# A change to a kernel

A Trainium2 kernel in raw Bass. Each change is traced through the code before it is run; then its result is given, and at the end why.

## The inputs

The reference program's inputs, by name, type and shape:

~~~text
L0_attn_x: float32 [1, 1024, 512]
L0_attn_wq_a: float32 [128, 512]
L0_attn_q_a_ln_w: float32 [128]
L0_attn_wq_b: float32 [4096, 128]
L0_attn_wkv_a: float32 [96, 512]
L0_attn_kv_a_ln_w: float32 [32]
L0_attn_wkv_b: float32 [6144, 32]
L0_attn_wo: float32 [512, 4096]
L0_ffn_gate_w: int32 [1376, 512]
L0_ffn_gate_s: float32 [1]
L0_ffn_up_w: int32 [1376, 512]
L0_ffn_up_s: float32 [1]
L0_ffn_down_w: int32 [512, 1376]
L0_ffn_down_s: float32 [1]
L0_c: float32 [1, 512]
L0_wmod: float32 [512, 3072]
~~~

## The kernel

This version passes the check below. Parts that the changes do not touch are left out, as marked.

~~~python
import concourse.bass as bass
from concourse import mybir
from concourse.alu_op_type import AluOpType as ALU
from contextlib import ExitStack
import math
import numpy as np
F32 = mybir.dt.float32
F32R = mybir.dt.float32r
BF16 = mybir.dt.bfloat16
I32 = mybir.dt.int32
ACT = mybir.ActivationFunctionType
AX = mybir.AxisListType
P = 128
S, D, H = 1024, 512, 32
R, L, HALF = 128, 32, 32
NOPE, VD = 64, 128
I = 1376
G, HG = 8, 4
KR = 2 * HALF + L
MASK_ROWS = P - KR - 1
KD = D // P
NS = S // P
QB = 512
NQB = S // QB
NC, IT = I // P, I % P
NCH = NC + 1
EPS_RMS, EPS_LN = 1e-6, 1e-5
FLOOR = 0.25
MASKED = -1e30
STEPS = [(qb, kt) for qb in range(NQB) for kt in range((qb + 1) * QB // P)]
NSTEP = len(STEPS)
ADDS = [s for s in range(NSTEP) if STEPS[s][1] > 0]
NADD = len(ADDS)
ROWS = R + KR + 2 * HALF
KV = R + 2 * HALF
COLUMN_PARTS, ROW_PARTS = [1, 0, 4, 3], [2, 5]
PARTS = [(qt, kt) for qt in range(NS) for kt in range(qt + 1)]
HANDED = (1,)
def is_diagonal(k):
    return PARTS[k][0] == PARTS[k][1]
def mask_levels():
    sizes = [4] * (MASK_ROWS - 3) + [5] * 3
    starts = [sum(sizes[:n]) for n in range(len(sizes))]
    assert sum(sizes) == P - 1
    return list(zip(starts, sizes))
def mask_rows():
    k = np.zeros((2, L, P), np.float32)
    q = np.zeros((2, L, P), np.float32)
    for n, (start, size) in enumerate(mask_levels()):
        hide, keep, near = (20, 32, 4) if size == 4 else (16, 23, 0)
        row, at = 1 + n, 0
        for i in range(size):
            if i > 0:
                at += hide + (keep if i % 2 == 0 else near)
            q[0, row, start + i] = -2.0 ** (hide - at)
            if i % 2 == 0:
                q[1, row, start + i] = -2.0 ** (hide - at)
            else:
                k[0, row, start + 1 + i:] = 2.0 ** at
            k[1, row, start + 1 + i:] = 2.0 ** at
    k[1, 0] = 1.0
    return np.concatenate([k, q]).transpose(1, 0, 2)
def softmax_scale():
    m = 0.1 * math.log(128.0) + 1.0
    return (NOPE + 2 * HALF) ** -0.5 * m * m
def width(s):
    qb, kt = STEPS[s]
    return min(QB, (qb + 1) * QB - kt * P)
def add_is_narrow(s):
    return width(s) <= 2 * P
def units_of(s):
    return width(s) // P
def first_tile(s):
    return (STEPS[s][0] + 1) * QB // P - units_of(s)
ORDER = sorted(range(NSTEP), key=lambda s: (STEPS[s][0], min(s, max(n for n in range(NSTEP) if STEPS[n][0] == STEPS[s][0]) - 1),
                                            units_of(s)))
EXPS = [(s, i, min(2, units_of(s) - i)) for s in ORDER for i in range(0, units_of(s), 2)]
NEXP = len(EXPS)
FIRST_EXP = [min(e for e in range(NEXP) if EXPS[e][0] == s) for s in range(NSTEP)]
LAST_EXP = [max(e for e in range(NEXP) if EXPS[e][0] == s) for s in range(NSTEP)]
DIAGONALS = [s for s in range(NSTEP) if first_tile(s) == STEPS[s][1]]
UNITS = [(s, i) for s in ORDER for i in range(units_of(s))]
NUNIT = len(UNITS)
LATE_VALUES = LATE_SUMS = (NSTEP - 2, NSTEP - 1)
WIDE_ADDS = [s for s in ADDS if not add_is_narrow(s)]
NARROW_ADDS = [s for s in ADDS if add_is_narrow(s)]
SHARED = [(s, s + 1) if units_of(s) == 2 else (s,) for s in ADDS if units_of(s) > 1]
SLOTS = 3
def slot_uses():
    uses, last, turn = {}, {}, 0
    for w in range(G):
        for n, steps in enumerate(SHARED):
            slot = turn % SLOTS if w < G - 1 else n % 2
            turn += 1
            column = 0
            for s in steps:
                uses[w, s] = (slot, column, last.get(slot))
                column += width(s)
            last[slot] = (w, steps[-1])
    return uses
USES = slot_uses()
def blocks_of(qb):
    return (qb + 1) * QB // P
class Signals:
    def __init__(self, sem):
        self.c, self.crow, self.small, self.rope, self.tables, self.wa = (
            sem("c_loaded"), sem("c_rows_loaded"), sem("small_loaded"), sem("rope_loaded"), sem("tables_loaded"), sem("wa_loaded"))
        self.x = [sem(f"x_tile{st}") for st in range(NS)]
        self.wm = [sem(f"wmod{n}_loaded") for n in range(6)]
        self.w, self.xr, self.wv = sem("weights_loaded"), sem("x_reloaded"), sem("wv_loaded")
        self.wo = [sem("wo_even_loaded"), sem("wo_odd_loaded")]
        self.const, self.one, self.silu, self.silur, self.scb = (
            sem("constants"), sem("bias_row"), sem("silu_c"), sem("silu_rows"), sem("scb"))
        self.lnq, self.bias = sem("lnq_scaled"), sem("projection_bias")
        self.m, self.mc, self.tw = sem("bias_products"), sem("mod_columns"), sem("shift_twice")
        self.mv, self.sq, self.rs, self.xn = sem("moments"), sem("roots"), sem("rstd"), sem("x_normal")
        self.wah, self.wal = sem("wa_high"), sem("wa_low")
        self.tr, self.hi, self.lo = sem("h_turned"), sem("h_high"), sem("h_low")
        self.pj, self.ss, self.rt, self.inv = sem("projected"), sem("squares"), sem("rms_roots"), sem("rms_inverse")
        self.rk, self.vr = sem("key_products"), sem("values_kept")
        self.cr, self.kr, self.t2 = sem("latents_read"), sem("key_made"), sem("latents_turned")
        self.qh, self.ql = sem("latents_high"), sem("latents_low")
        self.wf, self.wh, self.wl = sem("w_folded"), sem("w_high"), sem("w_low")
        self.side, self.free = sem("side_filled"), [sem(f"bank{b}_free") for b in RINGS[1]]
        self.rp = sem("rotary_products")
        self.re, self.th, self.lh, self.tl = sem("rotated"), sem("rot_high"), sem("latent_high"), sem("rot_low")
        self.q = [[sem(f"q_half{hf}_sent{h}") for h in range(HG)] for hf in range(2)]
        self.qr = [sem("first_rests0_sent"), sem("first_rests1_sent")]
        self.nm, self.nd = sem("maxima_joined"), sem("maxima_sent")
        self.gp, self.gcp = sem("gate_products"), sem("gates_copied")
        self.mask = sem("more_constants")
        self.mr, self.mm, self.mk, self.mq = (
            sem("mask_rows_loaded"), sem("mask_rows_made"), sem("mask_rows_even_sent"),
            [sem("mask_rows_odd_high_sent"), sem("mask_rows_odd_low_sent")])
        self.sc, self.p, self.pv = sem("scores"), sem("weights"), sem("values")
        self.ad = sem("added")
        self.o, self.rd, self.no = sem("values_copied"), sem("sums_inverted"), sem("values_normal")
        self.mh, self.gt = sem("fold_high"), sem("gate_floor")
        self.ah, self.al, self.y, self.yr, self.yg = (
            sem("attn_high"), sem("attn_low"), sem("products"), sem("products_gated"), sem("residual"))
        self.mv2, self.sq2, self.rs2, self.xn2 = sem("moments2"), sem("roots2"), sem("rstd2"), sem("x_normal2")
        self.tr2, self.full2, self.hi2, self.lo2 = sem("h2_turned"), sem("h2_full"), sem("h2_high"), sem("h2_low")
        self.fw = [sem("gates_even_loaded"), sem("gates_odd_loaded")]
        self.fd = [sem("down_even_loaded"), sem("down_odd_loaded")]
        self.fh, self.fl, self.fdh, self.fdl = sem("ffn_high"), sem("ffn_low"), sem("down_high"), sem("down_low")
        self.fg, self.fu, self.fsg, self.fhid = sem("gate"), sem("up"), sem("silu_gate"), sem("hidden")
        self.hh, self.hl = sem("hidden_high"), sem("hidden_low")
        self.y2, self.yr2, self.ot = sem("down"), sem("down_gated"), sem("out_tile")
        self.oh = sem("out_half")
        self.st = [sem("stored_even"), sem("stored_odd")]
class Memory:
    def __init__(self, nc):
        self.nc = nc
        self.at = 16512
        take = self.take
        self.ident = take("ident", [P, P])
        self.ones = take("ones", [P, L])
        self.gate_a = take("gate_a", [P, D])
        self.gate_b = take("gate_b", [P, D])
        self.lnq = take("lnq", [P, 1])
        self.cT = take("cT", [P, KD])
        self.silu_c = take("silu_c", [P, KD])
        self.ffn_s = take("ffn_s", [P, 3])
        self.mod_col = take("mod_col", [P, 4, KD])
        self.eps = take("eps", [P, 2])
        self.stats = take("stats", [P, NS, 6])
        self.shift = take("shift", [P, NS])
        self.mv = take("mv", [P, NS, 2])
        self.rstd = take("rstd", [P, NS])
        queries = self.at
        self.Q = take("Q", [P, 2, 2, NQB, HG, QB], F32R)
        self.TQ = take("TQ", [P, 3, 2, S], F32R)
        wide = self.at
        self.wide = take("wide", [P, NC, S])
        rest = self.at
        self.KH = take("KH", [P, S], F32R)
        self.KL = take("KL", [P, S], F32R)
        self.V = take("V", [P, NS, L])
        late = self.at
        self.QNH = take("QNH", [P, S], F32R)
        self.QNL = take("QNL", [P, S], F32R)
        self.sin = take("sin", [P, S])
        self.cos = take("cos", [P, S])
        big = self.at
        self.PR = take("PR", [P, 3, HG, QB])
        self.RD = take("RD", [P, QB])
        self.inverse = take("inverse", [P, QB // L])
        rotated = self.at
        self.RT = take("RT", [P, 4, 512])
        self.MX = take("MX", [P, NS, 2, HG, NS // 2, P // L])
        loaded = self.at
        self.WP = take("WP", [P, 2 * P])
        self.WN = take("WN", [P, HG // 2, R])
        self.WK = take("WK", [P, HG // 2, 2 * L])
        self.WF = take("WF", [P, 3 * P])
        self.WH = take("WH", [P, 3 * P], F32R)
        self.WL = take("WL", [P, 3 * P], F32R)
        self.at = max(self.at, loaded + 4 * 4 * D)
        folded_end = self.at
        self.NM = take("NM", [P, L], F32R)
        self.identb = take("identb", [P, P], BF16)
        self.c_rows = take("c_rows", [P, D])
        self.NMj = take("NMj", [P, 2, HG, NS // 2, P // L])
        self.at = wide
        self.WA = take("WA", [P, KD, ROWS])
        self.WAH = take("WAH", [P, KD, ROWS], F32R)
        self.WAL = take("WAL", [P, KD, ROWS], F32R)
        self.bias = take("bias", [P, ROWS], F32R)
        self.oner = take("oner", [P, P], F32R)
        self.twice = take("twice", [P, KD, P])
        self.rope_k = take("rope_k", [P, NS, 2, 2 * HALF])
        self.lnkv = take("lnkv", [P, L])
        self.squares = take("squares", [P, 2, R + L])
        self.ms = take("ms", [P, 2, 2])
        self.rms = take("rms", [P, 2, 2])
        self.qn = take("qn", [P, 2, R])
        self.rot = take("rot", [P, 2, 2, 2 * HALF])
        self.key = take("key", [P, 2, KR])
        low_early = take("low_early", [P, NS // 2, KD, P], F32R)
        self.mask_raw = take("mask_raw", [P, 2 * 2, P])
        self.mask_made = take("mask_made", [P, 2 * 2, P], F32R)
        assert self.at <= rest
        self.at = big + 4 * 2 * HG * QB
        low_late = take("low_late", [P, NS // 2, KD, P], F32R)
        self.hL = [low_early[:, st] for st in range(NS // 2)] + [low_late[:, st] for st in range(NS // 2)]
        self.at = queries + 4 * 2 * S * HG
        self.x = take("x_in", [P, NS, D])
        self.hH = take("hH", [P, NS, KD, P], F32R)
        assert self.at <= queries + 4 * 4 * S * HG
        self.at = late
        late_mod = [take(f"late_mod{n}", [P, KD, D]) for n in range(2)]
        assert self.at <= big
        self.at = loaded
        self.WVF = take("WV", [P, 2 * D])
        self.floor = take("floor", [P, 2, D])
        assert self.at <= folded_end
        self.at = late
        self.WI = take("WI", [P, 2, 2, KD, P], I32)
        self.DI = take("DI", [P, 2, D], I32)
        self.at = rotated
        self.AH = take("AH", [P, 2, G, P], F32R)
        self.AL = take("AL", [P, 2, G, P], F32R)
        assert self.at <= folded_end
        self.at = big
        self.Y = take("Y", [P, 2, D])
        self.xn2 = take("xn2", [P, 2, D])
        self.full2 = take("full2", [P, 2, KD, P])
        self.at = big
        self.DH = take("DH", [P, NCH, D], F32R)
        self.DL = take("DL", [P, NCH, D], F32R)
        self.at = rest
        self.Y2 = take("Y2", [P, 2, D])
        self.OT = take("OT", [P, 2, D])
        assert self.at <= late
        self.x1 = self.TQ[:, 0:2].bitcast(F32).rearrange("p b l (n d) -> p (b l n) d", d=D)
        self.wo_slot = self.TQ[:, 2].bitcast(F32)
        self.MH = self.Q[:, 0, 0].rearrange("p f h q -> p (f h) q")
        self.ML = self.Q[:, 0, 1].rearrange("p f h q -> p (f h) q")
        self.h2H, self.h2L = [self.Q[:, 1, hl].rearrange("p f h q -> p (f h q)").rearrange("p (k s) -> p k s", s=S)
                              for hl in range(2)]
        self.attn = self.wide[:, 0:G, :]
        self.SUM = [self.wide[:, G:G + 2, :].rearrange("p c (h q) -> p (c h) q", q=QB), self.PR[:, 2]]
        self.scb = self.RD[:].rearrange("p (k n) -> p k n", k=KD)
        self.mod_c = [self.PR[:, 0], self.PR[:, 1], late_mod[0][:], late_mod[1][:]]
        self.mod_r = [self.PR[:, 0], self.PR[:, 1]]
        self.WO = [self.RT[:], self.wo_slot.rearrange("p l (n d) -> p (l n) d", d=D)]
        self.WV = self.WVF[:].rearrange("p (g h l) -> p g h l", h=HG, l=L)
        self.RE = self.RT[:, 0::3, :]
        self.RT2 = self.PR[:, 2]
        self.RE2 = self.RT2[:, 0::3, :]
# ... lines 271 to 277 left out
    def take(self, name, shape, dt=F32):
        size = 2 if dt == BF16 else 4
        for n in shape[1:]:
            size *= n
        offset = self.at
        self.at += (size + 31) // 32 * 32
        assert self.at <= 229344, name
        return self.nc.alloc_sbuf_tensor_at(name, shape, dt, offset=offset)
    def hidden_part(self, hl, b):
        whole = self.Q[:, b, hl].rearrange("p f h q -> p (f h q)")
        lo = whole.shape[1] // 2 if b == 0 else 0
        return whole[:, lo:lo + NCH * P].rearrange("p (c n) -> p c n", n=P)
    def key_parts(self, b):
        return self.key[:, b].rearrange("p (n c) -> p c n", c=3)
    def slot(self, w, s):
        qb, kt = STEPS[s]
        if kt == 0:
            return self.SUM[qb]
        slot, column, _ = USES[w, s]
        if slot < 2:
            whole = self.PR[:, slot]
        elif w < G - 2:
            whole = self.attn[:, G - 2:G, :].rearrange("p c (h q) -> p (c h) q", q=QB)
        else:
            whole = self.TQ[:, 0].bitcast(F32).rearrange("p l (n q) -> p (l n) q", q=QB)
        return whole[:, :, column:column + width(s)]
    def out_of(self, g, qb):
        return self.attn[:, g, qb * QB:(qb + 1) * QB]
STAGE = [
# ... lines 307 to 311 left out
LAST = [
# ... lines 313 to 345 left out
def maxima_places(begin, end):
    places = [(begin + (end - begin) * k / len(PARTS), ("part", k), 0.7) for k in range(len(PARTS))]
    return places + [(end + 0.02, ("join",), 1.2), (end + 0.12, ("rows",), 0.3)]
def group_places(g, places):
    return [(place, (name[0], g) + name[1:], 0.0 if name[0] in ("even", "odd") and g in HANDED else busy)
            for place, name, busy in places]
TABLES = [stage_table(w) for w in range(G)]
FIRST_FOLDS = [("w", 0)]
FIRST_QUERIES = [[(kind, 0, hf) for kind in ("even", "odd", "lat", "low", "split")] for hf in range(2)]
FIRST_QUERIES[1].remove(("low", 0, 1))
FIRST_QUERIES[1].insert(3, ("w", 1))
MOD_STEPS = [("modstep", 0, n, k) for n in range(2) for k in range(KD)]
INPUT_STEPS = {2: FIRST_FOLDS, NS - 3: FIRST_QUERIES[0][0:2], NS - 2: FIRST_QUERIES[0][2:5],
               NS - 1: [("rest", 0, 0)] + MOD_STEPS[0:1], NS: MOD_STEPS[1:2]}
FIRST_MAXIMA = MOD_STEPS[2:3]
MOD_PIECES = dict(zip((6, 12, 17, 21, 25), ([step] for step in MOD_STEPS[3:])))
MOD_PIECES.update({8: [("modrow", 0, 0)], 30: [("modrow", 0, 1)]})
LOW_PIECES = {0: [("low", 0, 1)], 14: [("low", 1, 0)], len(PARTS) - 1: [("lat", 1, 1)]}
HANDED_PIECES = {3: [("even", 1, 0)], 7: [("odd", 1, 0)], 11: [("lat", 1, 0), ("sum", 1, 0)], 14: [("split", 1, 0)],
# ... lines 365 to 371 left out
BANKED = ("w", "even", "odd", "lat", "part", "rows", "den", "fold")
RINGS = ((5, 6, 7), (3, 4, 5, 6, 7))
FIRST_BANK = 3
def side_turns():
    order = sum(INPUT_STEPS.values(), []) + FIRST_QUERIES[1] + FIRST_MAXIMA
    for w in range(G):
        for names in TABLES[w]:
            order += names
    order.append(("den", G - 1, 1))
    return {key: n for n, key in enumerate(key for key in order if key[0] in BANKED)}
TURN = side_turns()
DEN0 = {w: TURN[("den", w, 0)] for w in range(G)}
DEN1 = {w: TURN[("den", w, 1)] for w in range(G)}
def side_banks():
    last, banks = {}, []
    wide = {TURN[key] for key in FIRST_MAXIMA if key[0] in BANKED}
    for turn in range(len(TURN) + 2):
        bank = min(RINGS[turn in wide], key=lambda b: (last.get(b, -1), b))
        last[bank] = turn
        banks.append(bank)
    return banks
BANKS = side_banks()
def bank_of(turn):
    return BANKS[turn]
def uses(bank, turn):
    return BANKS[:turn].count(bank)
def latent_bank(st):
    return 4 if st < NS - 1 else 2
def out_bank(st):
    return bank_of(len(TURN) + st % 2)
def freed(key):
    return uses(bank_of(TURN[key]), TURN[key]) + 1
def sp_program(nc, t, out, M, S_):
    sp = nc.sync
    def wait_free(engine, key):
        engine.wait_ge(S_.free[bank_of(TURN[key]) - FIRST_BANK], freed(key))
    def load_columns(n):
        sp.dma_start(M.mod_c[n], t["wmod_c"][n]).then_inc(S_.wm[n], 16)
    def load_rows(n):
        sp.wait_ge(S_.mc, n + 1)
        sp.dma_start(M.mod_r[n], t["wmod_r"][n]).then_inc(S_.wm[4 + n], 16)
    def load_weights(g):
        if g > 0:
            sp.wait_ge(S_.wl, g)
        sp.dma_start(M.WP[:], t["wq_pe"][g]).then_inc(S_.w, 16)
        sp.dma_start(M.WN[:].rearrange("p h r -> p (h r)"), t["wq_nope"][g]).then_inc(S_.w, 16)
        sp.dma_start(M.WK[:].rearrange("p h r -> p (h r)"), t["wk"][g]).then_inc(S_.w, 16)
    def send_queries(g, hf):
        cols = slice(hf * QB, hf * QB + QB)
        sp.wait_ge(S_.tl, 2 * g + hf + 1)
        if g > 1:
            sp.wait_ge(S_.sc, NEXP * (g - 2) + (FIRST_EXP[4] if hf == 0 else NEXP))
        for h in range(HG):
            sp.dma_start(M.Q[0:KR, g % 2, :, hf, h, :].bitcast(F32),
                         M.TQ[h * L:(h + 1) * L, :, :, cols].bitcast(F32)).then_inc(S_.q[hf][h], 16)
# ... lines 427 to 438 left out
    def send_maxima(g):
        wait_free(sp, ("rows", g))
        if g == 0:
            sp.wait_ge(S_.mk, 64)
        if g == 1:
            sp.wait_ge(S_.mq[1], 16)
        sp.dma_start(M.Q[KR:KR + 1, g % 2, 1].rearrange("p f h (n q) -> p (f h n) q", q=L).bitcast(F32),
                     M.NM[:].bitcast(F32)).then_inc(S_.nd, 16)
    def send_mask_rows(kind, dst, done):
        n = dst.shape[1] // P
        sp.dma_start(dst.rearrange("p (n q) -> p n q", q=P).bitcast(F32),
                     M.mask_made[KR:P, kind, :].bitcast(F32).unsqueeze(1).broadcast_to([P - KR, n, P])).then_inc(done, 16)
    def copy_mask_rows(hl):
        sp.dma_start(M.Q[KR:P, 1, hl].rearrange("p f h q -> p (f h q)").bitcast(F32),
                     M.Q[KR:P, 0, hl].rearrange("p f h q -> p (f h q)").bitcast(F32)).then_inc(S_.mq[hl], 16)
    def load_wo(m):
        if m >= 2:
            sp.wait_ge(S_.side, TURN[("fold", G - 1, m - 2)] + 1)
        sp.dma_start(M.WO[m % 2], t["wo"][m].rearrange("p (h d) -> p h d", h=HG)).then_inc(S_.wo[m % 2], 16)
    def load_gates(ch):
        b, m = ch % 2, P if ch < NC else IT
        for k, name in ((0, "gate_w"), (1, "up_w")):
            sp.dma_start(M.WI[:, b, k, :, 0:m], t[name][:, :, ch * P:ch * P + m]).then_inc(S_.fw[b], 16)
    def load_down(ch):
        b, m = ch % 2, P if ch < NC else IT
        sp.dma_start(M.DI[0:m, b, :], t["down_w"][ch * P:ch * P + m, :]).then_inc(S_.fd[b], 16)
# ... lines 465 to 518 left out
    for m in range(2, G):
        load_wo(m)
        if m == G - 1:
            third = max((w, s) for w, s in USES if USES[w, s][0] == 2)
            sp.wait_ge(S_.pv, NSTEP * third[0] + third[1] + 1)
            sp.wait_ge(S_.ad, NADD * third[0] + ADDS.index(third[1]) + 1)
            sp.dma_start(M.x1, t["x"].rearrange("(n p) d -> p n d", p=P)).then_inc(S_.xr, 16)
    sp.wait_ge(S_.mc, 2 + 2 * KD)
# ... lines 527 to 544 left out
def pe_program(nc, M, PS, S_):
    pe = nc.tensor
    def mod_rows(n, k):
        if k == 0:
            pe.wait_ge(S_.wm[4 + n], 16)
            pe.wait_ge(S_.scb, 1)
            pe.wait_ge(S_.lo, NS)
        ins = pe.matmul(PS[:, n, :], M.scb[:, k, :], M.mod_r[n][:, k, :], start=(k == 0), stop=(k == KD - 1))
        if k == KD - 1:
            ins.then_inc(S_.gp, 1)
    def shift_projected():
        pe.wait_ge(S_.wa, 16)
        pe.wait_ge(S_.tw, 1)
        for k in range(KD):
            ins = pe.matmul(PS[:, 5, 0:ROWS], M.twice[:, k, :], M.WA[:, k, :], start=(k == 0), stop=(k == KD - 1))
        ins.then_inc(S_.m, 1)
    def turn_inputs(st):
        b = st % 2
        pe.wait_ge(S_.xn, st + 1)
        if st >= 2:
            pe.wait_ge(S_.lo, st - 1)
        for d in range(KD):
            ins = pe.transpose(PS[:, b, d * P:(d + 1) * P], M.x[:, st, d * P:(d + 1) * P], M.ident[:])
        ins.then_inc(S_.tr, 1)
# ... lines 569 to 590 left out
    def turn_latents(st):
        b = st % 2
        half = PS[:, latent_bank(st), :]
        pe.wait_ge(S_.kr, st + 1)
        pe.wait_ge(S_.cr, st + 1)
        if 1 <= st < NS - 1:
            pe.wait_ge(S_.ql, st)
        pe.transpose(half[:, 0:P], M.qn[:, b, :], M.ident[:])
        pe.transpose(half[0:KR, P:2 * P], M.key[:, b, :], M.ident[:]).then_inc(S_.t2, 1)
    def side_bank(turn):
        bank = bank_of(turn)
        if uses(bank, turn) > 0:
            pe.wait_ge(S_.free[bank - FIRST_BANK], uses(bank, turn))
        return PS[:, bank, :]
    def fold_nope(g):
        bank = side_bank(TURN[("w", g)])
        pe.wait_ge(S_.w, 48 * (g + 1))
        for n in range(HG // 2):
            ins = pe.matmul(bank[:, 2 * n * L:2 * (n + 1) * L], M.WN[:, n, :], M.WK[:, n, :], start=True, stop=True)
        ins.then_inc(S_.side, 1)
# ... lines 611 to 620 left out
    def maxima_part(g, k):
        qt, kt = PARTS[k]
        f, rows = qt // 4, P if is_diagonal(k) else KR
        bank = side_bank(TURN[("part", g, k)])
        if kt == 0 and qt % 4 == 0:
            for h in range(HG):
                pe.wait_ge(S_.q[f][h], 16 * (g + 1))
        if k == 0 and g == 0:
            pe.wait_ge(S_.mk, 64)
        if k == 0 and g == 1:
            pe.wait_ge(S_.mq[0], 16)
        pe.matmul(bank, M.KH[0:rows, kt * P:(kt + 1) * P], M.Q[0:rows, g % 2, 0, f, :, qt % 4 * P:(qt % 4 + 1) * P],
                  start=True, stop=True).then_inc(S_.side, 1)
    def maxima_rows(g):
        bank = side_bank(TURN[("rows", g)])
        pe.wait_ge(S_.nm, 2 * g + 2)
        pe.transpose(bank[:, 0:P], M.NMj[:].rearrange("p f h n s -> p (f h n s)"), M.ident[:]).then_inc(S_.side, 1)
    def denominator(w, qb):
        bank = side_bank((DEN0, DEN1)[qb][w])
        pe.wait_ge(S_.ad, NADD * w + (3 if qb == 0 else NADD))
        for h in range(HG):
            ins = pe.matmul(bank[h * L:(h + 1) * L, :], M.ones[:], M.SUM[qb][:, h, :], start=True, stop=True)
        ins.then_inc(S_.side, 1)
    def fold_values(m):
        bank = side_bank(TURN[("fold", G - 1, m)])
        pe.wait_ge(S_.wv, 16)
        pe.wait_ge(S_.wo[m % 2], 16 * (m // 2 + 1))
        for h in range(HG):
            ins = pe.matmul(bank[h * L:(h + 1) * L, :], M.WV[:, m, h, :], M.WO[m % 2][:, h, :], start=True, stop=True)
        ins.then_inc(S_.side, 1)
# ... lines 651 to 666 left out
    def keep_busy(bank, times):
        for _ in range(times):
            pe.matmul(PS[:, bank, :], M.identb[:], M.identb[:].unsqueeze(1).broadcast_to([P, HG, P]), start=True, stop=True)
    def scores(w, s, i):
        qb, kt = STEPS[s]
        e = FIRST_EXP[s] + i // 2
        turn = NEXP * w + e
        if i % 2 == 0 and turn >= 2:
            pe.wait_ge(S_.p, turn - 1)
        ks = slice(kt * P, (kt + 1) * P)
        q0 = (first_tile(s) + i) * P - qb * QB
        qs = slice(q0, q0 + P)
# ... lines 679 to 695 left out
    def values(w, s):
        qb, kt = STEPS[s]
        wd = width(s)
        pe.wait_ge(S_.p, NEXP * w + LAST_EXP[s] + 1)
        if kt == 0 and 2 * w + qb > 0:
            pe.wait_ge(S_.o, 2 * w + qb)
        for h in range(HG):
            ins = pe.matmul(PS[h * L:(h + 1) * L, 4, QB - wd:QB], M.V[:, kt, :], M.slot(w, s)[:, h, :],
                            start=(kt == 0), stop=(kt == blocks_of(qb) - 1))
        ins.then_inc(S_.pv, 1)
    pe.wait_ge(S_.const, 5)
    turn_inputs(0)
# ... lines 708 to 762 left out
    def turn_hidden(st):
        b = st % 2
        pe.wait_ge(S_.xn2, st + 1)
        if st >= 2:
            pe.wait_ge(S_.full2, st - 1)
        for d in range(KD):
            ins = pe.transpose(PS[:, 1 + 2 * b, d * P:(d + 1) * P], M.xn2[:, b, d * P:(d + 1) * P], M.ident[:])
        ins.then_inc(S_.tr2, 1)
# ... lines 771 to 785 left out
    def gate_or_up(ch, hf, w):
        b, m = ch % 2, P if ch < NC else IT
        for n, (a, h) in enumerate(((M.FH, M.h2H), (M.FL, M.h2H), (M.FH, M.h2L))):
            for k in range(KD):
                ins = pe.matmul(PS[0:m, 4 * b + 2 * w + hf, :], a[b][:, w, k, 0:m],
                                h[:, k, hf * 512:(hf + 1) * 512],
                                start=(n == 0 and k == 0), stop=(n == 2 and k == KD - 1))
        if hf == 1:
            ins.then_inc((S_.fg, S_.fu)[w], 1)
# ... lines 795 to 835 left out
def act_program(nc, t, M, PS, S_):
# ... lines 837 to 842 left out
    def root(st):
        act.wait_ge(S_.mv, 2 * st + 2)
        act.activation(M.rstd[:, st:st + 1], M.mv[:, st, 1:2], ACT.Sqrt, bias=M.eps[:, 1:2]).then_inc(S_.sq, 1)
    def weights_modulated():
        act.wait_ge(S_.wa, 16)
        act.wait_ge(S_.mc, 1)
        for k in range(KD):
            ins = act.activation(M.WAH[:, k, :], M.WA[:, k, :], ACT.Copy, scale=M.mod_col[:, 0, k:k + 1])
        ins.then_inc(S_.wah, 1)
    def normalise_input(st):
        act.wait_ge(S_.rs, 2 * st + 2)
        act.activation(M.x[:, st, :], M.x[:, st, :], ACT.Identity, scale=M.rstd[:, st:st + 1],
                       bias=M.shift[:, st:st + 1]).then_inc(S_.xn, 1)
    def h_high(st):
        act.wait_ge(S_.tr, st + 1)
        act.activation(M.hH[:, st].rearrange("p k n -> p (k n)"), PS[:, st % 2, :], ACT.Copy).then_inc(S_.hi, 1)
# ... lines 859 to 870 left out
    def latents_high(st):
        b = st % 2
        cols = slice(st * P, (st + 1) * P)
        half = PS[:, latent_bank(st), :]
        act.wait_ge(S_.t2, st + 1)
        act.activation(M.QNH[:, cols], half[:, 0:P], ACT.Copy)
        act.activation(M.KH[0:KR, cols], half[0:KR, P:2 * P], ACT.Copy).then_inc(S_.qh, 1)
# ... lines 878 to 891 left out
    def queries_copied(kind, g, hf):
        turn = TURN[(kind, g, hf)]
        act.wait_ge(S_.side, turn + 1)
        act.wait_ge(S_.tl, 2 * g + hf - (1 if (g, hf) == (1, 0) else 0))
        act.activation(M.RT[:, ("even", "odd").index(kind), :], PS[:, bank_of(turn), :], ACT.Copy).then_inc(
            S_.free[bank_of(turn) - FIRST_BANK], 1)
# ... lines 898 to 907 left out
    def gate_copied(key):
        act.wait_ge(S_.gp, key[2] + 1)
        act.activation((M.gate_a, M.gate_b)[key[2]][:], PS[:, key[2], :], ACT.Copy).then_inc(S_.gcp, 1)
# ... lines 911 to 932 left out
    def attn_high(st):
        act.wait_ge(S_.no, 2 * (G - 1) + st * P // QB + 1)
        if st == 0:
            act.wait_ge(S_.side, TURN[("fold", G - 1, G - 1)] + 1)
        if st >= 2:
            act.wait_ge(S_.y, st - 1)
        act.activation(M.AH[:, st % 2], M.attn[:, :, st * P:(st + 1) * P], ACT.Copy).then_inc(S_.ah, 1)
    def exponentials(w, e):
        s, i, n = EXPS[e]
        qb, kt = STEPS[s]
        turn = NEXP * w + e
        act.wait_ge(S_.sc, turn + 1)
        if i == 0 and kt == 0:
            if w > 0:
                act.wait_ge(S_.side, (DEN0, DEN1)[qb][w - 1] + 1)
        elif i == 0 and USES[w, s][2] is not None:
            before, step = USES[w, s][2]
            act.wait_ge(S_.pv, NSTEP * before + step + 1)
            act.wait_ge(S_.ad, NADD * before + ADDS.index(step) + 1)
        if kt > 0 and i == 0 and w == G - 2 and USES[w, s][0] == 2:
            for hf in range(2):
                for h in range(HG):
# ... lines 955 to 958 left out
    def empty(w, qb):
        act.wait_ge(S_.pv, NSTEP * w + (4 if qb == 0 else NSTEP))
        if w == G - 2 and qb == 0:
            act.wait_ge(S_.ad, NADD * w)
        act.activation(M.out_of(w, qb), PS[:, 4, :], ACT.Copy).then_inc(S_.o, 1)
    root(0)
# ... lines 965 to 988 left out
    for w in range(G):
        for n, (s, i) in enumerate(UNITS):
# ... lines 991 to 993 left out
            for name in TABLES[w][n]:
                if name[0] == "values":
                    for before in name[2]:
                        if before in (3, NSTEP - 1):
                            empty(name[1], STEPS[before][0])
                else:
                    side(name)
    empty(G - 1, 1)
    def root2(st):
        b = st % 2
        act.wait_ge(S_.mv2, 2 * st + 2)
        act.activation(M.rstd[:, b:b + 1], M.mv[:, b, 1:2], ACT.Sqrt, bias=M.eps[:, 1:2]).then_inc(S_.sq2, 1)
# ... lines 1006 to 1014 left out
    def chunk_high(ch):
        b, m = ch % 2, P if ch < NC else IT
        act.wait_ge(S_.fw[b], 32 * (ch // 2 + 1))
        if ch >= 2:
            act.wait_ge(S_.fu, ch - 1)
        act.activation(M.FH[b][:, :, :, 0:m], M.WI[:, b, :, :, 0:m], ACT.Copy).then_inc(S_.fh, 1)
    act.wait_ge(S_.pv, NSTEP * G)
    act.wait_ge(S_.ad, NADD * G)
    act.activation(M.rstd[:, 2:3], M.eps[:, 1:2], ACT.Sqrt)
    for st in range(NS - 1):
# ... lines 1025 to 1031 left out
    def down_high(ch):
        m = P if ch < NC else IT
        act.wait_ge(S_.fd[ch % 2], 16 * (ch // 2 + 1))
        act.activation(M.DH[0:m, ch, :], M.DI[0:m, ch % 2, :], ACT.Copy).then_inc(S_.fdh, 1)
    def silu_gate(ch):
        b, m = ch % 2, P if ch < NC else IT
        act.wait_ge(S_.fg, ch + 1)
        if ch >= 1:
            act.wait_ge(S_.fhid, ch)
        act.activation(M.SG[0:m, :].rearrange("p (b n) -> p b n", b=2), PS[0:m, 4 * b:4 * b + 2, :], ACT.Silu,
                       scale=M.ffn_s[0:m, 0:1]).then_inc(S_.fsg, 1)
    def hidden_high(st, rest):
        b = st % 2
        if not rest:
            if st >= 2:
                act.wait_ge(S_.y2, st - 1)
            act.activation(M.HH[b][:, 0:NC, :], M.wide[:, :, st * P:(st + 1) * P], ACT.Copy).then_inc(S_.hh, 1)
        else:
            act.activation(M.HH[b][0:IT, NC, :], M.hid_rest[0:IT, st * P:(st + 1) * P], ACT.Copy).then_inc(S_.hh, 1)
# ... lines 1051 to 1074 left out
def dve_program(nc, M, PS, S_):
    dve = nc.vector
    def moments(st):
        dve.wait_ge(S_.x[st], 16)
        dve.bn_stats(M.stats[:, st, :], M.x[:, st, :]).then_inc(S_.mv, 1)
        dve.wait_ge(S_.mv, 2 * st + 1)
        dve.bn_aggr(M.mv[:, st, :], M.stats[:, st, :]).then_inc(S_.mv, 1)
    def inverse_root(st):
        dve.wait_ge(S_.sq, st + 1)
        dve.reciprocal(M.rstd[:, st:st + 1], M.rstd[:, st:st + 1]).then_inc(S_.rs, 1)
        dve.wait_ge(S_.rs, 2 * st + 1)
        dve.tensor_scalar(M.shift[:, st:st + 1], M.mv[:, st, 0:1], M.rstd[:, st:st + 1], -1.0, ALU.mult,
                          ALU.mult).then_inc(S_.rs, 1)
    def mod_column(n, d):
        return dve.tensor_tensor_reduce(out=M.mod_c[n][:, d, :], in0=M.mod_c[n][:, d, :], in1=M.c_rows[:], scale=1.0,
                                        scalar=1.0 if n % 2 == 0 else 0.0, op0=ALU.mult, op1=ALU.add,
                                        accum_out=M.mod_col[:, n, d:d + 1])
    def mod_first(n):
        dve.wait_ge(S_.silur, 1)
        dve.wait_ge(S_.wm[n], 16)
        for d in range(KD):
            ins = mod_column(n, d)
        ins.then_inc(S_.mc, 1)
    def shift_twice():
        dve.wait_ge(S_.mc, 2)
        dve.wait_ge(S_.one, 2)
        dve.tensor_copy(M.twice[:, :, 0:L + 1:L], M.mod_col[:, 1, :].unsqueeze(2).broadcast_to([P, KD, 2])).then_inc(S_.tw, 1)
    def mod_late(n, d):
        dve.wait_ge(S_.wm[n], 16)
        mod_column(n, d).then_inc(S_.mc, 1)
    def weights_rest():
        dve.wait_ge(S_.wah, 1)
        for k in range(KD):
            ins = dve.scalar_tensor_tensor(out=M.WAL[:, k, :], in0=M.WA[:, k, :], scalar=M.mod_col[:, 0, k:k + 1],
                                           in1=M.WAH[:, k, :].bitcast(F32), op0=ALU.mult, op1=ALU.subtract)
        ins.then_inc(S_.wal, 1)
    def shift_split():
        dve.wait_ge(S_.m, 1)
        dve.tensor_copy(M.bias[:], PS[:, 5, 0:ROWS]).then_inc(S_.bias, 1)
        dve.wait_ge(S_.bias, 1)
        low = M.bias[L:L + 1, :]
        dve.tensor_tensor(low, PS[L:L + 1, 5, 0:ROWS], low.bitcast(F32), ALU.subtract).then_inc(S_.bias, 1)
    def h_low(st):
        dve.wait_ge(S_.hi, st + 1)
        dve.tensor_tensor(M.hL[st].rearrange("p k n -> p (k n)"), PS[:, st % 2, :],
                          M.hH[:, st].rearrange("p k n -> p (k n)").bitcast(F32), ALU.subtract).then_inc(S_.lo, 1)
# ... lines 1121 to 1135 left out
    def latents_low(st):
        b = st % 2
        cols = slice(st * P, (st + 1) * P)
        half = PS[:, latent_bank(st), :]
        dve.wait_ge(S_.qh, st + 1)
        dve.tensor_tensor(M.QNL[:, cols], half[:, 0:P], M.QNH[:, cols].bitcast(F32), ALU.subtract)
        dve.tensor_tensor(M.KL[0:KR, cols], half[0:KR, P:2 * P], M.KH[0:KR, cols].bitcast(F32),
                          ALU.subtract).then_inc(S_.ql, 1)
# ... lines 1144 to 1165 left out
    def latent(g, hf):
        turn = TURN[("lat", g, hf)]
        cols = slice(hf * 512, hf * 512 + 512)
        dve.wait_ge(S_.lh, 2 * g + hf + 1)
        dve.tensor_tensor(M.TQ[:, 2, 1, cols], PS[:, bank_of(turn), :], M.TQ[:, 2, 0, cols].bitcast(F32),
                          ALU.subtract).then_inc(S_.free[bank_of(turn) - FIRST_BANK], 1)
    def part_reduced(g, k):
        qt, kt = PARTS[k]
        turn = TURN[("part", g, k)]
        if k == 0 and g == 0:
            dve.wait_ge(S_.mask, 2)
        dve.wait_ge(S_.side, turn + 1)
        dve.tensor_reduce(M.MX[:, kt, qt // 4, :, qt % 4, :],
                          PS[:, bank_of(turn), :].rearrange("p (h s q) -> p h s q", h=HG, q=L), axis=AX.X, op=ALU.max,
                          apply_transpose=True).then_inc(S_.free[bank_of(turn) - FIRST_BANK], 1)
# ... lines 1181 to 1189 left out
    def rows_reduced(g):
        turn = TURN[("rows", g)]
        dve.wait_ge(S_.side, turn + 1)
        if g > 0:
            dve.wait_ge(S_.nd, 16 * g)
        dve.tensor_reduce(M.NM[:], PS[:, bank_of(turn), 0:P].rearrange("p (k q) -> p q k", q=L), axis=AX.X, op=ALU.max,
                          negate=True).then_inc(S_.free[bank_of(turn) - FIRST_BANK], 1)
    def sums_copied(w, qb):
        turn = (DEN0, DEN1)[qb][w]
        dve.wait_ge(S_.side, turn + 1)
        if 2 * w + qb > 0:
            dve.wait_ge(S_.no, 2 * w + qb)
        dve.transpose(M.RD[:], PS[:, bank_of(turn), :]).then_inc(S_.free[bank_of(turn) - FIRST_BANK], 1)
    def invert(w, qb):
        half = 2 * w + qb
        dve.wait_ge(S_.free[bank_of((DEN0, DEN1)[qb][w]) - FIRST_BANK], freed(("den", w, qb)))
        dve.reciprocal(M.inverse[:], M.RD[:].rearrange("p (n l) -> p n l", l=L)[:, :, 0]).then_inc(S_.rd, 1)
        dve.wait_ge(S_.rd, 2 * half + 1)
        dve.transpose(M.RD[:].rearrange("p (n l) -> p n l", l=L),
                      M.inverse[:].unsqueeze(2).broadcast_to([P, QB // L, L])).then_inc(S_.rd, 1)
# ... lines 1210 to 1252 left out
    def add(w, s):
        qb, kt = STEPS[s]
        wd = width(s)
        j = ADDS.index(s)
        dve.wait_ge(S_.p, NEXP * w + LAST_EXP[s] + 1)
        if kt == 1:
            dve.wait_ge(S_.pv, NSTEP * w + s)
        if NADD * w + j > 0:
            dve.wait_ge(S_.ad, NADD * w + j)
        sums = M.SUM[qb][:, :, QB - wd:QB]
        dve.tensor_tensor(sums, sums, M.slot(w, s), ALU.add).then_inc(S_.ad, 1)
    dve.wait_ge(S_.const, 5)
    dve.wait_ge(S_.silu, 1)
# ... lines 1266 to 1283 left out
        if st > 0 and st + 3 < NS:
            inverse_root(st + 3)
        if st + 1 < NS:
            h_low(st + 1)
        if st == 0:
            inverse_root(st + 3)
        if st + 4 < NS:
            moments(st + 4)
        if st == 0:
            dve.wait_ge(S_.rope, 16)
            dve.wait_ge(S_.small, 48)
        if st < NS:
            scale(st)
        if st > 0:
            latents_low(st - 1)
        if st == 1:
            dve.tensor_scalar(M.lnq[:], M.lnq[:], softmax_scale(), None, ALU.mult).then_inc(S_.lnq, 1)
        if st == NS - 3:
            dve.wait_ge(S_.tables, 32)
        for key in INPUT_STEPS.get(st, ()):
            side(key)
    for key in FIRST_QUERIES[1] + FIRST_MAXIMA:
        side(key)
    for w in range(G):
        for n in range(NUNIT):
            for name in TABLES[w][n]:
                if name[0] == "add" and name[2] in WIDE_ADDS:
                    add(name[1], name[2])
                else:
                    side(name)
    for s in LATE_SUMS:
        if s in WIDE_ADDS:
            add(G - 1, s)
    def attn_low(st):
        dve.wait_ge(S_.ah, st + 1)
        dve.tensor_tensor(M.AL[:, st % 2], M.attn[:, :, st * P:(st + 1) * P], M.AH[:, st % 2].bitcast(F32),
                          ALU.subtract).then_inc(S_.al, 1)
    def gated(st):
        b = st % 2
        dve.wait_ge(S_.y, st + 1)
        if st >= 2:
            dve.wait_ge(S_.yg, st - 1)
        dve.tensor_tensor(M.Y[:, b], PS[:, out_bank(st), :], M.gate_a[:], ALU.mult).then_inc(S_.yr, 1)
    def normalise2(st):
        b = st % 2
        dve.wait_ge(S_.yg, st + 1)
        dve.bn_stats(M.stats[:, b, :], M.x1[:, st, :]).then_inc(S_.mv2, 1)
        dve.wait_ge(S_.mv2, 2 * st + 1)
        dve.bn_aggr(M.mv[:, b, :], M.stats[:, b, :]).then_inc(S_.mv2, 1)
        dve.wait_ge(S_.sq2, st + 1)
        dve.reciprocal(M.rstd[:, b:b + 1], M.rstd[:, b:b + 1]).then_inc(S_.rs2, 1)
        dve.wait_ge(S_.rs2, st + 1)
        if st >= 2:
            dve.wait_ge(S_.tr2, st - 1)
        dve.tensor_scalar(M.xn2[:, b, :], M.x1[:, st, :], M.mv[:, b, 0:1], M.rstd[:, b:b + 1],
                          ALU.subtract, ALU.mult).then_inc(S_.xn2, 1)
    def h2_high(st):
        dve.wait_ge(S_.full2, st + 1)
        dve.tensor_copy(M.h2H[:, :, st * P:(st + 1) * P], M.full2[:, st % 2]).then_inc(S_.hi2, 1)
    def chunk_low(ch):
        b, m = ch % 2, P if ch < NC else IT
        dve.wait_ge(S_.fh, ch + 1)
        dve.tensor_tensor(M.FL[b][:, :, :, 0:m], M.WI[:, b, :, :, 0:m], M.FH[b][:, :, :, 0:m].bitcast(F32),
                          ALU.subtract).then_inc(S_.fl, 1)
    attn_low(0)
    attn_low(1)
    sums_copied(G - 1, 1)
    invert(G - 1, 1)
    for st in range(NS - 1):
        gated(st)
        if st + 2 < NS:
            attn_low(st + 2)
        if st == 0:
            for d in range(KD):
                mod_late(3, d)
        if st >= 2:
            h2_high(st - 2)
        normalise2(st)
        if st == NS // 2:
            chunk_low(0)
    gated(NS - 1)
    chunk_low(1)
    h2_high(NS - 3)
    normalise2(NS - 1)
    h2_high(NS - 2)
    h2_high(NS - 1)
    def down_low(ch):
        m = P if ch < NC else IT
        dve.wait_ge(S_.fdh, ch + 1)
        dve.tensor_tensor(M.DL[0:m, ch, :], M.DI[0:m, ch % 2, :], M.DH[0:m, ch, :].bitcast(F32),
                          ALU.subtract).then_inc(S_.fdl, 1)
    def hidden(ch):
        b, m = ch % 2, P if ch < NC else IT
        dve.wait_ge(S_.fsg, ch + 1)
        dve.wait_ge(S_.fu, ch + 1)
        dve.scalar_tensor_tensor(
            out=M.wide[:, ch, :] if ch < NC else M.hid_rest[0:m, :],
            in0=PS[0:m, 4 * b + 2:4 * b + 4, :].rearrange("p b n -> p (b n)"), scalar=M.ffn_s[0:m, 1:2],
            in1=M.SG[0:m, :], op0=ALU.mult, op1=ALU.mult).then_inc(S_.fhid, 1)
    def hidden_low(st, rest):
        b = st % 2
        dve.wait_ge(S_.hh, 2 * st + 1 + rest)
        if not rest:
            dve.tensor_tensor(M.HL[b][:, 0:NC, :], M.wide[:, :, st * P:(st + 1) * P], M.HH[b][:, 0:NC, :].bitcast(F32),
                              ALU.subtract).then_inc(S_.hl, 1)
        else:
            dve.tensor_tensor(M.HL[b][0:IT, NC, :], M.hid_rest[0:IT, st * P:(st + 1) * P],
                              M.HH[b][0:IT, NC, :].bitcast(F32), ALU.subtract).then_inc(S_.hl, 1)
    def gated2(st):
        b = st % 2
        dve.wait_ge(S_.y2, st + 1)
        if st >= 2:
            dve.wait_ge(S_.ot, st - 1)
        for cols in (slice(0, D),) if st < NS - 1 else (slice(0, D // 2), slice(D // 2, D)):
            dve.scalar_tensor_tensor(out=M.Y2[:, b, cols], in0=PS[:, 4 + b, cols], scalar=M.ffn_s[:, 2:3],
                                     in1=M.gate_b[:, cols], op0=ALU.mult, op1=ALU.mult).then_inc(S_.yr2, 1)
    hidden(0)
    down_low(0)
    for ch in range(2, NCH):
        chunk_low(ch)
        down_low(ch - 1)
        hidden(ch - 1)
    down_low(NC)
    hidden_low(0, 0)
    hidden(NC)
    hidden_low(0, 1)
    for st in range(NS):
        if st < NS - 1:
            hidden_low(st + 1, 0)
            hidden_low(st + 1, 1)
        gated2(st)
    dve.wait_ge(S_.st[1], 16 * (NS // 2 - 1))
    for half in range(2):
        cols = slice(half * D // 2, (half + 1) * D // 2)
        dve.wait_ge(S_.yr2, NS + half)
        dve.tensor_tensor(M.OT[:, 1, cols], M.x1[:, NS - 1, cols], M.Y2[:, 1, cols], ALU.add).then_inc(S_.oh, 1)
def pool_program(nc, M, S_):
    pool = nc.gpsimd
    pool.memset(M.ident[:], 0.0).then_inc(S_.const, 1)
    pool.memset(M.ones[:], 1.0).then_inc(S_.const, 1)
    pool.memset(M.eps[:, 0:1], EPS_RMS).then_inc(S_.const, 1)
    pool.memset(M.eps[:, 1:2], EPS_LN).then_inc(S_.const, 1)
    pool.wait_ge(S_.const, 4)
    pool.affine_select(out=M.ident[:], in_=M.ident[:], compare_op=ALU.not_equal, fill=1.0,
                       base=0, pattern=[[-1, P]], channel_multiplier=1).then_inc(S_.const, 1)
    pool.wait_ge(S_.const, 5)
    pool.memset(M.oner[:].bitcast(F32), 1.0).then_inc(S_.one, 1)
    pool.wait_ge(S_.one, 1)
    pool.memset(M.twice[:], 0.0).then_inc(S_.one, 1)
    pool.wait_ge(S_.one, 2)
    pool.memset(M.identb[:], 0.0).then_inc(S_.mask, 1)
    pool.memset(M.MX[:], MASKED).then_inc(S_.mask, 1)
    pool.wait_ge(S_.mask, 1)
    pool.affine_select(out=M.identb[:], in_=M.identb[:], compare_op=ALU.not_equal, fill=1.0, base=0,
                       pattern=[[-1, P]], channel_multiplier=1).then_inc(S_.mask, 1)
    pool.wait_ge(S_.mask, 3)
    pool.wait_ge(S_.mr, 16)
    pool.tensor_copy(M.mask_made[KR:P], M.mask_raw[KR:P]).then_inc(S_.mm, 1)
    pool.wait_ge(S_.mm, 1)
    def keys(st):
        b = st % 2
        rot = M.rot[:, b].rearrange("p r (c n) -> p r c n", c=2)
        pool.wait_ge(S_.rk, st + 1)
        if st >= 2:
            pool.wait_ge(S_.t2, st - 1)
        pool.tensor_tensor(M.key_parts(b)[:, 0:2], rot[:, 0], rot[:, 1], ALU.add).then_inc(S_.kr, 1)
        pool.wait_ge(S_.cr, st + 1)
        pool.tensor_copy(M.V[:, st, :], M.key_parts(b)[:, 2]).then_inc(S_.vr, 1)
    def weights_low(g):
        pool.wait_ge(S_.wh, g + 1)
        pool.tensor_tensor(M.WL[:], M.WF[:], M.WH[:].bitcast(F32), ALU.subtract).then_inc(S_.wl, 1)
    def rotate(g, hf):
        for kind in ("even", "odd"):
            pool.wait_ge(S_.free[bank_of(TURN[(kind, g, hf)]) - FIRST_BANK], freed((kind, g, hf)))
        rt = M.RT2 if (g, hf) == (0, 1) else M.RT
        pool.tensor_tensor(rt[:, 0, :], rt[:, 0, :], rt[:, 1, :], ALU.subtract).then_inc(S_.re, 1)
        pool.tensor_tensor(rt[:, 3, :], rt[:, 2, :], rt[:, 3, :], ALU.add).then_inc(S_.re, 1)
    def rotate_even(g, hf):
        cols = slice(hf * 512, hf * 512 + 512)
        half = 2 * (g - 1) + hf
        pool.wait_ge(S_.free[bank_of(TURN[("even", g, hf)]) - FIRST_BANK], freed(("even", g, hf)))
        pool.tensor_tensor(M.RT[:, 3, :], M.RT[:, 0, :], M.sin[:, cols], ALU.mult).then_inc(S_.rp, 1)
        pool.wait_ge(S_.rp, 4 * half + 1)
        pool.tensor_tensor(M.RT[:, 0, :], M.RT[:, 0, :], M.cos[:, cols], ALU.mult).then_inc(S_.rp, 1)
    def rotate_odd(g, hf):
        cols = slice(hf * 512, hf * 512 + 512)
        half = 2 * (g - 1) + hf
        pool.wait_ge(S_.free[bank_of(TURN[("odd", g, hf)]) - FIRST_BANK], freed(("odd", g, hf)))
        pool.tensor_tensor(M.RT[:, 2, :], M.RT[:, 1, :], M.cos[:, cols], ALU.mult).then_inc(S_.rp, 1)
        pool.wait_ge(S_.rp, 4 * half + 3)
        pool.tensor_tensor(M.RT[:, 1, :], M.RT[:, 1, :], M.sin[:, cols], ALU.mult).then_inc(S_.rp, 1)
    def rotated_sum(g, hf):
        pool.wait_ge(S_.rp, 4 * (2 * (g - 1) + hf) + 4)
        pool.tensor_tensor(M.RT[:, 0, :], M.RT[:, 0, :], M.RT[:, 1, :], ALU.subtract).then_inc(S_.re, 1)
        pool.tensor_tensor(M.RT[:, 3, :], M.RT[:, 2, :], M.RT[:, 3, :], ALU.add).then_inc(S_.re, 1)
    def narrow_add(w, s):
        qb, kt = STEPS[s]
        wd = width(s)
        j = ADDS.index(s)
        pool.wait_ge(S_.p, NEXP * w + LAST_EXP[s] + 1)
        pool.wait_ge(S_.ad, NADD * w + j)
        sums = M.SUM[qb][:, :, QB - wd:QB]
        pool.tensor_tensor(sums, sums, M.slot(w, s), ALU.add).then_inc(S_.ad, 1)
    def split_low(g, hf):
        cols = slice(hf * 512, hf * 512 + 512)
        if (g, hf) != (0, 1):
            pool.wait_ge(S_.free[bank_of(TURN[("lat", g, hf)]) - FIRST_BANK], freed(("lat", g, hf)))
        pool.wait_ge(S_.th, 2 * g + hf + 1)
        pool.tensor_tensor(M.TQ[:, 0:2, 1, cols], M.RE2 if (g, hf) == (0, 1) else M.RE, M.TQ[:, 0:2, 0, cols].bitcast(F32),
                           ALU.subtract).then_inc(S_.tl, 1)
    def normalise(w, qb):
        pool.wait_ge(S_.o, 2 * w + qb + 1)
        pool.wait_ge(S_.rd, 2 * (2 * w + qb + 1))
        pool.tensor_tensor(M.out_of(w, qb), M.out_of(w, qb), M.RD[:], ALU.mult).then_inc(S_.no, 1)
    def side(key):
        kind, g = key[0:2]
        if kind == "w":
            weights_low(g)
        elif kind == "even" and g in HANDED:
            rotate_even(g, key[2])
        elif kind == "odd" and g in HANDED:
            rotate_odd(g, key[2])
        elif kind == "sum":
            rotated_sum(g, key[2])
        elif kind == "odd" and (g, key[2]) != (0, 0):
            rotate(g, key[2])
        elif kind == "rest" or kind == "split" and (g, key[2]) != (0, 0):
            split_low(g, key[2])
        elif kind == "norm":
            normalise(g, key[2])
    for st in range(NS + 1):
        if st < NS:
            keys(st)
        if st == NS - 3:
            pool.wait_ge(S_.tables, 32)
        for key in INPUT_STEPS.get(st, ()):
            side(key)
    for key in FIRST_QUERIES[1] + FIRST_MAXIMA:
        side(key)
    for w in range(G):
        for n in range(NUNIT):
            for name in TABLES[w][n]:
                if name[0] == "add" and name[2] in NARROW_ADDS:
                    narrow_add(name[1], name[2])
                else:
                    side(name)
    for s in LATE_SUMS:
        if s in NARROW_ADDS:
            narrow_add(G - 1, s)
    normalise(G - 1, 1)
    def residual(st):
        pool.wait_ge(S_.yr, st + 1)
        pool.tensor_tensor(M.x1[:, st, :], M.x1[:, st, :], M.Y[:, st % 2], ALU.add).then_inc(S_.yg, 1)
    def h2_low(st):
        pool.wait_ge(S_.hi2, st + 1)
        cols = slice(st * P, (st + 1) * P)
        pool.tensor_tensor(M.h2L[:, :, cols], M.full2[:, st % 2], M.h2H[:, :, cols].bitcast(F32),
                           ALU.subtract).then_inc(S_.lo2, 1)
    pool.wait_ge(S_.xr, 16)
    for st in range(NS):
        residual(st)
        if st >= 2:
            h2_low(st - 2)
    h2_low(NS - 2)
    h2_low(NS - 1)
    for st in range(NS - 1):
        b = st % 2
        pool.wait_ge(S_.yr2, st + 1)
        if st >= 2:
            pool.wait_ge(S_.st[b], 16 * (st // 2))
        pool.tensor_tensor(M.OT[:, b], M.x1[:, st, :], M.Y2[:, b], ALU.add).then_inc(S_.ot, 1)
def build(nc, t, out):
    with ExitStack() as top:
        S_ = Signals(lambda name: top.enter_context(nc.semaphore(name)))
        PS = top.enter_context(nc.psum_tensor("PS", [P, 8, 512], F32))
        M = Memory(nc)
        sp_program(nc, t, out, M, S_)
        act_program(nc, t, M, PS, S_)
        pool_program(nc, M, S_)
        dve_program(nc, M, PS, S_)
        pe_program(nc, M, PS, S_)
        nc.all_engine_barrier()
def rotary_tables():
    dim, base, factor, orig = 2 * HALF, 10000.0, 128.0, 1024
    def corr(r):
        return dim * math.log(orig / (r * 2 * math.pi)) / (2 * math.log(base))
    low, high = max(math.floor(corr(32.0)), 0), min(math.ceil(corr(1.0)), dim - 1)
    hi = high + 0.001 if low == high else float(high)
    ramp = np.clip((np.arange(dim // 2, dtype=np.float32) - low) / (hi - low), 0.0, 1.0)
    keep = 1.0 - ramp
    extra = 1.0 / base ** (np.arange(0, dim, 2, dtype=np.float32) / dim)
    inv = extra / factor * (1.0 - keep) + extra * keep
    freqs = np.outer(np.arange(S, dtype=np.float32), inv)
    return np.cos(freqs).astype(np.float32), np.sin(freqs).astype(np.float32)
def kernel(**inputs):
    import concourse.bacc as bacc
    from concourse.bass_utils import run_bass_kernel_spmd
    a = {k: np.asarray(v) for k, v in inputs.items()}
    cosT, sinT = (m.T for m in rotary_tables())
    wq = a["L0_attn_wq_b"].reshape(G, HG, NOPE + 2 * HALF, R)
    pe_rows = wq[:, :, NOPE:, :].reshape(G, HG, HALF, 2, R)
    wkv = a["L0_attn_wkv_b"].reshape(G, HG, NOPE + VD, L)
    ckv, kpe = a["L0_attn_wkv_a"][:L], a["L0_attn_wkv_a"][L:]
    wa = np.concatenate([a["L0_attn_wq_a"], kpe[0::2], kpe[1::2], ckv, kpe[1::2], kpe[0::2]], 0)
    pairs = lambda w: w[:, :, :NOPE, :].reshape(G, HG // 2, 2, NOPE, -1).transpose(0, 2, 3, 1, 4)
    wk = np.zeros((G, 2, NOPE, HG // 2, 2, L), np.float32)
    for n in range(2):
        wk[:, n, :, :, n, :] = pairs(wkv)[:, n]
    chunks = lambda w: w.T.reshape(KD, P, -1).transpose(1, 0, 2)
    t = {
        "x": a["L0_attn_x"][0],
        "c": a["L0_c"].reshape(KD, P).T,
        "c_rows": np.tile(a["L0_c"], (P, 1)),
        "wmod_c": a["L0_wmod"].reshape(D, 6, KD, P).transpose(1, 3, 2, 0)[COLUMN_PARTS],
        "wmod_r": a["L0_wmod"].reshape(KD, P, 6, D).transpose(2, 1, 0, 3)[ROW_PARTS],
        "wa": chunks(wa),
        "lnq": a["L0_attn_q_a_ln_w"].reshape(R, 1),
        "lnkv": np.tile(a["L0_attn_kv_a_ln_w"], (P, 1)),
        "ffn_s": np.tile(np.concatenate([a["L0_ffn_gate_s"], a["L0_ffn_up_s"], a["L0_ffn_down_s"]]), (P, 1)),
        "cos": np.tile(cosT, (4, 1)),
        "sin": np.tile(sinT, (4, 1)),
        "rope_k": np.stack([np.concatenate([cosT, cosT]).T, np.concatenate([-sinT, sinT]).T], 1)
                  .reshape(NS, P, 2, 2 * HALF).transpose(1, 0, 2, 3),
        "wq_pe": pe_rows.transpose(0, 4, 3, 1, 2).reshape(G, R, 2 * P),
        "wq_nope": pairs(wq).reshape(G, P, HG // 2 * R),
        "wk": wk.reshape(G, P, HG * L),
        "wv": wkv[:, :, NOPE:, :].transpose(2, 0, 1, 3).reshape(VD, G * HG * L),
        "wo": a["L0_attn_wo"].reshape(D, G, HG, VD).transpose(1, 3, 2, 0).reshape(G, VD, HG * D),
        "mask_rows": mask_rows(),
        "gate_w": chunks(a["L0_ffn_gate_w"]),
        "up_w": chunks(a["L0_ffn_up_w"]),
        "down_w": a["L0_ffn_down_w"].T,
    }
    nc = bacc.Bacc("TRN2", target_bir_lowering=False, num_devices=1)
    arrays, aps = {}, {}
    for name, v in t.items():
        v = np.ascontiguousarray(v)
        arrays["in_" + name] = v
        aps[name] = nc.dram_tensor("in_" + name, v.shape, mybir.dt.from_np(v.dtype), kind="ExternalInput").ap()
    out = nc.dram_tensor("out_0", (S, D), F32, kind="ExternalOutput").ap()
    build(nc, aps, out)
    r = run_bass_kernel_spmd(nc, [arrays], core_ids=[0])
    return r.results[0]["out_0"].reshape(1, S, D)
~~~

## The check

Each version is built for the chip and then run in the instruction-level simulator with its race detector on. The run must end, and the outputs must be finite and agree with the reference within bounds. A version can fail by a data race, a semaphore race, a deadlock, NaN or inf, wrong values, a read of memory that it has not written, or a refusal by the build. The simulator fills memory that was never written with NaN and refuses most reads of bytes that still belong to an earlier tile.

## Change 1, to the kernel above

~~~diff
--- before.py
+++ after.py
@@ -67,7 +67,7 @@
     qb, kt = STEPS[s]
     return min(QB, (qb + 1) * QB - kt * P)
 def add_is_narrow(s):
-    return width(s) <= 2 * P
+    return width(s) <= 3 * P
 def units_of(s):
     return width(s) // P
 def first_tile(s):
~~~

### Trace

1. One hunk. `add_is_narrow(s)` goes from `width(s) <= 2 * P` to `width(s) <= 3 * P`. It feeds `WIDE_ADDS` and `NARROW_ADDS`, so it picks the engine that adds a step into `M.SUM[qb]` and increments `S_.ad`. No allocation, shape or bank changes in the printed lines.

2. The lists by number. With QB = 512, STEPS has 4 + 8 entries, so NSTEP = 12. Widths are 512, 384, 256, 128 for s = 0 to 3, then 512 for s = 4 to 8, and 384, 256, 128 for s = 9, 10, 11. ADDS is 1, 2, 3, 5 to 11, so NADD = 10. NARROW_ADDS was 2, 3, 10, 11 and becomes 1, 2, 3, 9, 10, 11. WIDE_ADDS becomes 5, 6, 7, 8. Two adds per group move from `add` on the Vector engine to `narrow_add` on GpSimd: s = 1 (qb 0, kt 1) and s = 9 (qb 1, kt 5).

3. Is each add still made exactly once? Both loops walk `TABLES[w][n]`; the Vector loop tests WIDE_ADDS, the GpSimd loop NARROW_ADDS, and these partition ADDS. LATE_SUMS is (10, 11), both narrow before and after. The count per group stays 10. The placement comes from `stage_table`, which is left out.

4. Are the operands legal on GpSimd? `sums` is a slice of `self.wide`; `M.slot(w, s)` lies in `PR`, `attn` or `TQ`. All are SBUF and fp32. The Trainium skill's PSUM page bars GpSimd from PSUM only, so the engine accepts them.

5. Does the shared `ad` count stay ordered? `narrow_add` has `pool.wait_ge(S_.ad, NADD * w + j)`. In group 0, s = 1 has j = 0 and waits for 0; s = 2 waits for 1, s = 3 for 2, and s = 5 on Vector for 3. In group 3, s = 1 waits for 30. Each increment follows its predecessor, so the counter remains a single chain across the two engines.

6. Step 9 compared. `add` would wait for p >= 20w + 18 and ad >= 10w + 7; `narrow_add` waits for the same values. Its kt is 5, so the branch `if kt == 1` never applied. It loses nothing.

7. Step 1 compared. `add` has
`if kt == 1: dve.wait_ge(S_.pv, NSTEP * w + s)`,
which for s = 1 is pv >= 12w + 1. `narrow_add` has no wait on `S_.pv` at all. That wait had covered the completion of `values(w, 0)`. What does it protect? `slot` returns `self.SUM[qb]` when kt = 0, so `values(w, 0)` streams `M.SUM[0][:, h, :]` as a matmul operand, columns 0 to 511 of each head. The add for s = 1 writes `M.SUM[0][:, :, 128:512]` in place. Columns 128 to 511 are therefore read by TensorE and overwritten by GpSimd.

8. Do the remaining waits order them? EXPS runs s = 0 as e 0 and 1, s = 1 as e 2 and 3. The moved add waits for p >= 20w + 4. `values(w, 0)` itself waits for p >= 20w + 2 and, for w > 0, o >= 2w. Thus both become ready close together, and p counts only ScalarE's exponentials; nothing in it counts the values product. `ad` >= 10w counts adds of earlier groups only.

9. Does slot reuse supply the order? `exponentials` for s = 1 waits on the slot's former user. In group 0 the slot is fresh. In group 1, turn 8 gives slot 2, last used at turn 5 by (0, 8), so pv >= 9, far below the 13 needed. In group 7, n = 0 gives slot 0, again an earlier user. None reaches 12w + 1.

10. Could TensorE's queue order help? e 3 needs the scores of unit 6, which wait for p >= 20w + 2. If `values(w, 0)` were issued before those scores, TensorE's in-order matmul completion, which the skill's TensorE page states, would cover the read. The place comes from `stage_table` and `STAGE`, left out. No printed wait fixes it, and the explicit pv wait is now gone for step 1. Step 5 (kt 1, width 512) stays on Vector and keeps pv >= 12w + 5.

11. Other readers of the sums: `denominator` waits for ad >= 10w + 3 or 10w + 10, and the next group's step 0 waits for the denominator. These are unaffected, and the new GpSimd waits are on p and ad alone.

12. Weighing. The finding is the write of `SUM[0]` by GpSimd for s = 1 against TensorE's read in `values(w, 0)`, with the only explicit ordering dropped. The one escape is the unseen table order. The forecast is a data race on SUM[0], met first in group 0.

Verdict before the run: it fails with a data race (chance of passing: 13 in 100).

### Result

The version failed with a data race.

~~~text
RaceCondition: Single-core race (core 0)
READ(wide_65) without proper synchronization with prior op WRITE(wide_65) which is Pool instruction #56, but this READ is only synchronized with Pool instructions through #53.
Prior Instruction I-1649 :  PL TensorTensor wait:S[added]>=0 out=[dt.float32@wide_65_set+8320:[[10240, 128], [512, 4], [1, 384]]] in=[dt.float32@wide_65_set+8320:[[10240, 128], [512, 4], [1, 384]], dt.float32@PR_73_set:[[6144, 128], [512, 4], [1, 384]]] op=AluOpType.add  update:S[added]++1
Current Instruction I-4074 :  PE Matmult wait:S[weights]>=2 out=[dt.float32@PS_set+2048:[[4096, 32], [1, 512]]] in=[dt.float32@wide_65_set+8192:[[10240, 128], [1, 512]], dt.float32@V_68_set:[[256, 128], [1, 32]]] start_tensor_calc=True stop_tensor_calc=False tile_size=(128, 32) tile_position=(0, 0) 
~~~

## Trying a fix

Step 7 found it: Pool #56 (I-1649) is the group 0 add for s = 1, writing from wide element 8320, 384 columns per head; I-4074 is head 0 of `values(0, 0)`, reading 512 from 8192. `narrow_add` needs the pv wait that `add` has for kt = 1.

~~~diff
--- before.py
+++ after.py
@@ -1482,4 +1482,6 @@
         j = ADDS.index(s)
         pool.wait_ge(S_.p, NEXP * w + LAST_EXP[s] + 1)
+        if kt == 1:
+            pool.wait_ge(S_.pv, NSTEP * w + s)
         pool.wait_ge(S_.ad, NADD * w + j)
         sums = M.SUM[qb][:, :, QB - wd:QB]
~~~

With pv >= 12w + 1 the product of step 0 has read SUM[0] before GpSimd overwrites it, in every group. Step 9 has kt 5 and needs no such wait. The new risk is a circular wait, since GpSimd now stalls on TensorE ahead of its other side work; Vector held the same wait at the same table place, so that is unlikely. A second race hidden behind the first is the remaining doubt. Chance of passing: 86 in 100.

The patched version passed the check.

The pass confirms that the `pv` wait cures the fault; the patched version was not run on a chip. It also shows that in the simulator GpSimd's stall closes no circular wait and that no further race appears, both of which the forecast left open, since the order of the tables is left out. That `pv` >= 12w + 1 stands for the product of step 0 rests on those tables too: `values(w, 0)` must be the first product of its group, and the pass agrees with that. The change keeps its aim: both moved adds stay on GpSimd.

## Why change 1 failed

An in-place write must wait until every other engine's read of the old bytes has completed, and adds chained by `ad` say nothing of a matmul that none of them has waited for, directly or through another engine. Before the change, `add` supplied that order under `if kt == 1:`. A chip is exposed too: the Trainium skill's architecture page says that engines run in parallel and synchronize only through semaphores.

The trace in hindsight. Step 7 decided it: it found both the shared columns and the lost wait.

Step 4 is false in "`sums` is a slice of `self.wide`". That holds for qb 0; for qb 1, such as the moved s = 9, `SUM[1]` is `self.PR[:, 2]`. It is still SBUF, so the conclusion stands.

Step 10 left open whether the table order, in the left-out `stage_table`, might protect the read. The result settles that it did not. Step 3 rests partly on that table as well. The slot arithmetic of step 9, `pv` >= 9 against 13, holds.

To carry over. When a threshold moves work from one engine's helper to another's, compare the two helpers' waits line by line for each moved index. A wait under a condition such as `kt == 1` may guard an in-place write that the receiving helper never had to guard.
